# A change to a kernel

A Trainium2 kernel in raw Bass for eight cores. Each change is traced through the code before it is run; then its result is given, and at the end why.

## The inputs

From the reference program:

~~~python
kernel_name = 'mk_decoder_postln_d2_seqx_r8_d0ede3'
~~~

The reference program's inputs, by name, type and shape, before any split over the cores:

~~~text
x: float32 [16, 64, 512]
ctx_4096: float32 [16, 64, 512]
L0_attn_weight_qkv: float32 [6144, 512]
L0_attn_weight_proj: float32 [512, 4096]
L0_xattn_Wq: float32 [512, 512]
L0_xattn_bq: float32 [512]
L0_xattn_Wk: float32 [512, 512]
L0_xattn_bk: float32 [512]
L0_xattn_Wv: float32 [512, 512]
L0_xattn_bv: float32 [512]
L0_xattn_interference: float32 [16, 4, 4]
L0_xattn_amp: float32 [1]
L0_xattn_Wo: float32 [512, 512]
L0_xattn_bo: float32 [512]
L0_ffn_W_base: float32 [512, 512]
L0_ffn_b_base: float32 [512]
L0_ffn_W_router: float32 [8, 512]
L0_ffn_b_router: float32 [8]
L0_ffn_lora_A: float32 [8, 512, 16]
L0_ffn_lora_B: float32 [8, 16, 512]
L1_attn_Wq: float32 [4096, 512]
L1_attn_Wk: float32 [1024, 512]
L1_attn_Wv: float32 [1024, 512]
L1_attn_Wo: float32 [512, 4096]
L1_xattn_Wq: float32 [512, 512]
L1_xattn_bq: float32 [512]
L1_xattn_Wk: float32 [512, 128]
L1_xattn_bk: float32 [128]
L1_xattn_Wv: float32 [512, 128]
L1_xattn_bv: float32 [128]
L1_xattn_Wo: float32 [512, 512]
L1_xattn_bo: float32 [512]
L1_ffn_router_w: float32 [512, 16]
L1_ffn_router_b: float32 [16]
L1_ffn_router_bias: float32 [16]
L1_ffn_ew1: float32 [16, 512, 128]
L1_ffn_eb1: float32 [16, 128]
L1_ffn_ew2: float32 [16, 512, 128]
L1_ffn_eb2: float32 [16, 128]
L1_ffn_ew3: float32 [16, 128, 512]
L1_ffn_eb3: float32 [16, 512]
L1_ffn_sw1: float32 [512, 256]
L1_ffn_sb1: float32 [256]
L1_ffn_sw2: float32 [512, 256]
L1_ffn_sb2: float32 [256]
L1_ffn_sw3: float32 [256, 512]
L1_ffn_sb3: float32 [512]
~~~

## The kernel

This version passes the check below. Parts that the changes do not touch are left out, as marked.

~~~python
from contextlib import ExitStack
import numpy as np
import concourse.bass as bass
from concourse import mybir
F32 = mybir.dt.float32
F32R = mybir.dt.float32r
ALU = mybir.AluOpType
ACT = mybir.ActivationFunctionType
AX = mybir.AxisListType
CORES = 8
P = 128
SEQ_A, SEQ_B, DM = 16, 64, 512
BATCHES = SEQ_A // CORES
KC = DM // P
GROUPS, QPG, HD = 8, 4, 128
HEADS = GROUPS * QPG
SB = SEQ_B
# ... lines 18 to 30 left out
def wait(engine, semaphore, value):
    if value > 0:
        engine.wait_ge(semaphore, value)
# ... lines 34 to 41 left out
class WeightStream:
# ... lines 43 to 72 left out
    def high(self, act, n):
# ... lines 74 to 77 left out
        self.nc.scalar.copy(self.w_hi[:, m % SPLIT_SLOTS, 0:w], self.raw[:, n % RAW_SLOTS, 0:w]).then_inc(self.hi_done, 1)
# ... lines 79 to 83 left out
    def ready(self, pe, n):
        if n in self.split_at:
            pe.wait_ge(self.lo_done, self.split_at[n] + 1)
        else:
            self.arrived(pe, n)
# ... lines 89 to 91 left out
    def columns(self, n, start, stop):
        return self.raw[:, n % RAW_SLOTS, start:stop]
class Core:
    def __init__(self, nc, ctx, d):
        self.nc, self.d = nc, d
        sb = lambda name, shape, dt=F32: ctx.enter_context(nc.sbuf_tensor(name, shape, dt))
        self.stream = WeightStream(nc, ctx, d["weights"])
        self.x = sb("x", [P, DM])
        self.xT = sb("xT", [P, KC, P])
        self.ident = sb("ident", [P, P])
        self.ctx_raw = sb("ctx_raw", [P, KC, P])
        self.bank = ctx.enter_context(nc.psum_tensor("banks", [P, 8, 512], F32))
        self.sem = lambda name: nc.alloc_semaphore(name=name)
        self.norm_semaphores = [self.sem("norm_" + name) for name in Norm.NAMES]
        self.cross_semaphores = [self.sem("cross_" + name) for name in CrossAttention.NAMES]
        self.still = sb("still", [P, P])
# ... lines 108 to 112 left out
    def project(self, pe, out, blocks, n, start=True, stop=True, source=None, chunks=range(KC)):
        x = self.xT if source is None else source
        per_block = KC // len(blocks)
        for k in chunks:
            if k % per_block == 0:
                self.stream.ready(pe, blocks[k // per_block])
            col = k % per_block * n
            mm = pe.matmul(out, x[:, k, :], self.stream.columns(blocks[k // per_block], col, col + n),
                           start=start and k == 0, stop=stop and k == KC - 1, skip_group_check=True)
        return mm
# ... lines 123 to 127 left out
class Norm:
    CHAIN = 6
    HALF = DM // 2
    NAMES = ("step", "dev_done", "normed", "turned", "x_front_done", "x_back_done")
    def __init__(self, core, ctx, name, i, out_bank, turn_banks, out_done):
        self.core, self.nc, self.i = core, core.nc, i
        sb = lambda n, shape: ctx.enter_context(core.nc.sbuf_tensor(f"{name}_{n}", shape, F32))
# ... lines 135 to 140 left out
    def rows(self, dve):
# ... lines 142 to 147 left out
        nc.vector.tensor_scalar(self.neg_half[:], self.mv[:, 1:2], -0.5, -0.5 * EPS, ALU.mult, ALU.add).then_inc(self.step, 1)
        dve.wait_ge(self.dev_done, self.i + 1)
        nc.vector.reciprocal(self.rstd[:], self.dev[:]).then_inc(self.step, 1)
# ... lines 151 to 154 left out
        nc.vector.scalar_tensor_tensor(out=self.rstd[:], in0=self.newton[:], scalar=1.5, in1=self.rstd[:],
                                       op0=ALU.add, op1=ALU.mult).then_inc(self.step, 1)
# ... lines 157 to 161 left out
    def root(self, act, after=None):
# ... lines 163 to 168 left out
    def turn(self, pe):
        for h in range(2):
            pe.wait_ge(self.normed, 2 * self.i + h + 1)
            for k in range(KC // 2):
                col = h * self.HALF + k * P
                mm = pe.transpose(self.turn_banks[h][:, k * P:(k + 1) * P], self.core.x[:, col:col + P], self.core.ident[:])
            mm.then_inc(self.turned, 1)
    def front(self, act):
        act.wait_ge(self.turned, 2 * self.i + 1)
        self.nc.scalar.copy(self.halves(self.core.xT, 0), self.turn_banks[0]).then_inc(self.x_front_done, 1)
    def back(self, dve):
        dve.wait_ge(self.turned, 2 * self.i + 2)
        self.nc.vector.tensor_copy(self.halves(self.core.xT, 1), self.turn_banks[1]).then_inc(self.x_back_done, 1)
    def ready(self, pe):
        pe.wait_ge(self.x_front_done, self.i + 1)
        pe.wait_ge(self.x_back_done, self.i + 1)
class Constants:
    def __init__(self, core, ctx, name, widths, rows={}):
        self.d = {n: core.d[f"{name}_{n}"] for n in widths}
        self.rows = rows
# ... lines 189 to 199 left out
class ColumnAttention:
    def __init__(self, core, ctx):
        self.core, self.nc = core, core.nc
        sb = lambda name, shape, dt=F32, where=ctx: where.enter_context(core.nc.sbuf_tensor(f"l0a_{name}", shape, dt))
# ... lines 204 to 207 left out
        self.top, self.total, self.inv = [sb(n, [P, QUARTERS, QUARTER_PAIRS]) for n in ("top", "total", "inv")]
# ... lines 209 to 225 left out
        self.wq, self.wk = {}, {}
# ... lines 227 to 234 left out
        self.rows = [block(BLOCK, (self.averaged[5], 2 * (i + 1))) for i in range(JS // 2)]
        self.wv, self.wo = [], {}
# ... lines 237 to 243 left out
    def sync(self, sp):
        core, d = self.core, self.core.d
        sp.dma_start(core.xT[:].rearrange("p k n -> p (k n)"), d["xqT"]).then_inc(self.xq_loaded, 16)
# ... lines 247 to 249 left out
        sp.dma_start(core.ident[:], d["ident"]).then_inc(core.ident_loaded, 16)
# ... lines 251 to 253 left out
        sp.dma_start(core.ctx_raw[:].rearrange("p k n -> p (k n)"), d["ctxT"]).then_inc(core.ctx_loaded, 16)
    def prob_bank(self, q):
        return (4, 5, 0, 1)[q]
    def tensor(self, pe):
        core, bank, stream = self.core, self.core.bank, self.core.stream
        def query(g):
            wait(pe, self.qT_lo_done, g - 1)
            per_block = KC // len(self.wq[g])
            for k in range(KC):
# ... lines 263 to 265 left out
                for h in range(QPG):
                    col = k % per_block * DM + h * HD
                    mm = pe.matmul(bank[:, g % 2, h * P:(h + 1) * P], stream.columns(n, col, col + HD), core.xT[:, k, :],
                                   start=k == 0 and h == 0, stop=k == KC - 1, skip_group_check=True)
            mm.then_inc(self.q_done, 1)
        def absorb(g):
            pe.wait_ge(self.qT_lo_done, g + 1)
            stream.ready(pe, self.wk[g // 2])
            for c in range(KC):
                wait(pe, (self.qk_even_done, self.qk_odd_done)[c % 2], 2 * (g - 1) + c // 2 + 1)
                col = g % 2 * DM + c * P
                w_hi, w_lo = stream.halves(self.wk[g // 2], col, col + P)
                three_pass(pe, bank[:, 4 + c, :], w_hi, w_lo, self.qT_hi[:, g % 2], self.qT_lo[:, g % 2], True, True).then_inc(self.absorbed, 1)
        def scores(q, j):
            wait(pe, self.masked, q - 1)
# ... lines 281 to 289 left out
        def turn_scores(q):
# ... lines 291 to 293 left out
            wait(pe, self.shifted, q - 1)
# ... lines 295 to 297 left out
        def turn_probs(q):
            pe.wait_ge(self.prob_ready, q + 1)
# ... lines 300 to 303 left out
        def average(j):
# ... lines 305 to 308 left out
            for c in (2, 3, 0, 1):
                for r in range(2):
                    b, rows = 4 + 2 * (c // 2) + r, slice(64 * r, 64 * (r + 1))
                    if c % 2 == 0:
                        wait(pe, self.u_back_done if c == 2 else self.u_front_done, 2 * (j - 1) + r + 1)
                    col = j % 2 * DM + c * P
                    mm = pe.matmul(bank[:, b, c % 2 * 2 * P:(c % 2 + 1) * 2 * P], stream.columns(self.rows[j // 2], col, col + P)[rows],
                                   self.pbd[rows, j].rearrange("p i n -> p (i n)"), start=True, stop=True,
                                   skip_group_check=True, tile_position=(64 * r, 0))
                    if c % 2 == 1:
                        mm.then_inc(self.averaged[b], 1)
        def values(g):
            wait(pe, self.o_lo_done, g - 1)
            if g % 2 == 0:
                stream.ready(pe, self.wv[g // 2])
            for n, k in enumerate((2, 3, 0, 1)):
                if g == 0 and k % 2 == 0:
                    pe.wait_ge(self.u_back_done if k == 2 else self.u_front_done, 2 * JS)
                col = g % 2 * DM + k * P
# ... lines 328 to 387 left out
    def next_outputs(self, g):
        blocks = [n for pair in self.wo.values() for n in pair]
        return blocks[2:3] if g == 0 else blocks[2 * g + 1:2 * g + 3]
    def scalar(self, act):
        nc, bank, stream = self.nc, self.core.bank, self.core.stream
        def read_absorbed(g):
            for c in (1, 3):
                act.wait_ge(self.absorbed, KC * g + c + 1)
                nc.scalar.copy(*self.absorbed_keys(g, c)).then_inc(self.qk_odd_done, 1)
        for g in range(GROUPS):
            act.wait_ge(self.q_done, g + 1)
            wait(act, self.absorbed, KC * (g - 1))
            nc.scalar.copy(self.qT_hi[:, g % 2], bank[:, g % 2, :]).then_inc(self.qT_hi_done, 1)
# ... lines 401 to 408 left out
        def read_probs(q):
            act.wait_ge(self.prob_turned, q + 1)
            nc.scalar.copy(*self.diagonal(q, 0))
            nc.scalar.copy(*self.diagonal(q, 1)).then_inc(self.pbd_front_done, 1)
        def read_averages(j):
            for r in range(2):
                act.wait_ge(self.averaged[4 + r], j + 1)
                nc.scalar.copy(*self.averages(j, 0, r)).then_inc(self.u_front_done, 1)
# ... lines 417 to 429 left out
        for g in range(GROUPS):
            act.wait_ge(self.o_done, g + 1)
            wait(act, self.out_done, 2 * (g - 1))
            nc.scalar.copy(*self.by_row(self.oT_hi, g)).then_inc(self.o_hi_done, 1)
# ... lines 434 to 436 left out
        nc, bank, stream = self.nc, self.core.bank, self.core.stream
# ... lines 438 to 451 left out
    def vector_softmax(self, dve):
        nc, bank = self.nc, self.core.bank
        def mask_scores(q):
            dve.wait_ge(self.scores_done, q + 1)
            wait(dve, self.scores_turned, q - 1)
            nc.vector.tensor_tensor(self.sT[:, q % 2], bank[:, q % 2, 0:2 * P].rearrange("p (j n) -> p j n", j=2),
                                    bcast(self.mask[:], 1, 2), ALU.add).then_inc(self.masked, 1)
# ... lines 459 to 464 left out
        def row_totals(q):
            dve.wait_ge(self.exp_done, q + 1)
            nc.vector.tensor_reduce(self.total[:, q], self.prob[:, q], AX.X, ALU.add).then_inc(self.total_done, 1)
            dve.wait_ge(self.total_done, q + 1)
            nc.vector.reciprocal(self.inv[:, q], self.total[:, q]).then_inc(self.inv_done, 1)
# ... lines 470 to 502 left out
        nc, stream = self.nc, self.core.stream
# ... lines 504 to 511 left out
    def gpsimd(self, pool):
        nc = self.nc
        nc.gpsimd.memset(self.core.eps[:], EPS).then_inc(self.core.eps_set, 1)
        nc.gpsimd.memset(self.pbd[:], 0.0).then_inc(self.zeroed, 1)
        for q in range(QUARTERS):
# ... lines 517 to 524 stand in the diff
    def __init__(self, core, ctx, name, mixed, before, small, mix=None):
        self.core, self.nc, self.mixed, self.before, self.small, self.mix = core, core.nc, mixed, before, small, mix
        self.unit_rows = 32 if mixed else 64
        self.places = 0 if mixed else 4
        self.W, self.U, self.D = DM // self.unit_rows // 2, P // self.unit_rows, 8 if mixed else 16
        if mixed:
            self.D = 1
# ... lines 532 to 538 stand in the diff
        self.Vmask = sb("Vmask", [P, 2, 2 * DM + 5 * self.D])
        self.prob = sb("prob", [P, 4, 8, SB])
        self.probT = sb("probT", [P, 2, 4, P])
        self.top, self.total, self.inv = [sb(n, [P, 4, 8]) for n in ("top", "total", "inv")]
        self.oT = sb("oT", [P, KC, P])
        self.row_mask, self.unit_mask, self.bo = small["row_mask"], small["unit_mask"], small["bo"]
        self.biases = small["biases"][:].rearrange("p (i c) -> p i c", i=3)
        if mixed:
# ... lines 547 to 554 stand in the diff
        self.once, self.past, self.norm = (1, 0, 0) if mixed else (2, DM // 32 // 2, 3)
        block = core.stream.block
        self.wk = [block(BLOCK, (self.k_done, self.once)) for _ in range(2)]
        self.wv = [block(BLOCK, (self.v_done, self.once)) for _ in range(2)] if mixed else [block(KC * P, (self.v_done, self.once))]
        self.wq = [block(BLOCK, (self.q_done, self.once)) for _ in range(2)]
        self.wo = [block(BLOCK, (self.out_done, self.once)) for _ in range(2)]
# ... lines 561 to 578 stand in the diff
        pe.wait_ge(self.kT_done, self.once)
        for c in range(KC):
            mm = pe.matmul(bank[:, 0, c * P:(c + 1) * P], self.mix[:, c, :], self.KT[:, c, :], start=True, stop=True, skip_group_check=True)
        mm.then_inc(self.k_mixed, 1)
    def mix_values(self, pe):
        bank = self.core.bank
        pe.wait_ge(self.vT_done, self.once)
# ... lines 586 to 595 stand in the diff
        def scores(w):
            wait(pe, self.shifted, self.past + w - 3)
            pe.wait_ge(self.q_ready, self.places + w // 2 + 1)
            for i in range(2):
                place, _, c = self.unit(w, i)
                for b in range(2):
                    mm = pe.matmul(bank[b * SB:(b + 1) * SB, w % 4, i * 4 * SB:(i + 1) * 4 * SB],
                                   self.Qunit[:, c, place, b * SB:(b + 1) * SB], self.Kmask[:, c, :, b * SB:(b + 1) * SB],
                                   start=True, stop=True, skip_group_check=True)
            mm.then_inc(self.scores_done, 1)
        def turn_probs(w):
            pe.wait_ge(self.prob_ready, self.past + w + 1)
            wait(pe, self.probT_ready, self.past + w)
            for i in range(4):
                mm = pe.transpose(pP[:, i * P:(i + 1) * P], self.prob[:, w % 4, 2 * i:2 * i + 2, :].rearrange("p a b -> p (a b)"), core.ident[:])
            mm.then_inc(self.prob_turned, 1)
        def attend(w):
            pe.wait_ge(self.probT_ready, self.past + w + 1)
            if w == 0:
                pe.wait_ge(self.v_masked, self.once)
            for i in range(2):
                _, r, c = self.unit(w, i)
                for b in range(2):
                    for pair in range(2):
                        col = pair * DM + c * P
                        mm = pe.matmul(pO[r, c, b * SB:(b + 1) * SB], self.Vmask[:, b, col + r.start:col + r.stop],
# ... lines 622 to 636 stand in the diff
            mm.then_inc(self.q_mixed, 1)
        pe.wait_ge(self.k_ready, self.once)
        pe.wait_ge(self.qT_done, self.once)
        for w in range(3):
            scores(w)
            if w == 0 and self.mixed:
# ... lines 643 to 650 left out
                attend(w - 1)
        attend(self.W - 1)
        pe.wait_ge(self.q_ready, self.places + self.U)
        pe.wait_ge(self.x_biased, self.once)
# ... lines 655 to 669 stand in the diff
        if self.mixed:
            act.wait_ge(self.k_mixed, self.once)
            keys = bank[:, 0, :].rearrange("p (c n) -> p c n", c=KC)
        else:
            act.wait_ge(self.kT_done, self.once)
            keys = self.KT[:]
        for m in range(4):
            ins = nc.scalar.activation(self.Kmask[:, :, m, :], keys, ACT.Copy, scale=self.row_mask[:, m:m + 1])
        ins.then_inc(self.k_ready, 1)
# ... lines 679 to 685 stand in the diff
        ins.then_inc(self.v_masked, 1)
    def masked_v(self, b, m2):
        D, width = self.D, DM + 2 * self.D
        rows = self.Vmask[m2 * SB:(m2 + 1) * SB, b, D * m2:D * m2 + 2 * width]
        to = rows.rearrange("p (pair q) -> p pair q", pair=2)[:, :, 0:DM].rearrange("p pair (k r) -> p pair k r", r=4 * D)
        if self.mixed:
            v = self.core.bank[b * SB:(b + 1) * SB, 6, :]
            src = v.rearrange("p (k pair m d) -> p pair k m d", pair=2, m=2, d=D)[:, :, :, m2]
        else:
            v = self.v_rows[b * SB:(b + 1) * SB, 0:P]
            src = v.rearrange("p (k d) -> p k d", d=D).unsqueeze(1).broadcast_to([SB, 2, P // D, D])
# ... lines 697 to 704 stand in the diff
        def read_probT(w):
            act.wait_ge(self.prob_turned, self.past + w + 1)
            wait(act, self.av_done, self.past + w - 1)
            nc.scalar.copy(self.probT[:, w % 2].rearrange("p i n -> p (i n)"), bank[:, 4, :]).then_inc(self.probT_ready, 1)
        def exponent(w):
            act.wait_ge(self.shifted, self.past + w + 1)
# ... lines 711 to 715 left out
            if w + 3 < self.W:
                exponent(w + 3)
        act.wait_ge(self.av_done, self.past + self.W)
        nc.scalar.copy(self.oT[:].rearrange("p c n -> p (c n)"), bank[:, 6, :]).then_inc(self.o_done, 1)
# ... lines 720 to 730 stand in the diff
        if self.mixed:
            nc.vector.tensor_scalar(self.inter, self.inter, self.amp[:, 0:1], 0.1, ALU.mult, ALU.mult).then_inc(self.mix_step, 1)
            dve.wait_ge(self.mix_step, 1)
            for c in range(KC):
                nc.vector.tensor_tensor(self.mix[:, c, :].rearrange("p (h j) -> p h j", j=4), bcast(self.same[:], 2, 4),
                                        bcast(self.inter[:, c], 1, 32), ALU.mult).then_inc(self.mix_step, 1)
                dve.wait_ge(self.mix_step, 2 + 2 * c)
                nc.vector.tensor_tensor(self.mix[:, c, :], self.mix[:, c, :], core.ident[:], ALU.add).then_inc(self.mix_step, 1)
    def add_bias(self, to, b, i):
        return self.nc.vector.tensor_tensor(to[:], self.core.bank[:, b, :].rearrange("p (c n) -> p c n", c=KC),
# ... lines 741 to 751 stand in the diff
            dve.wait_ge(self.qT_done, self.once)
            queries = self.QT[:]
        for place in range(self.U):
            nc.vector.tensor_scalar(self.Qunit[:, :, place, :], queries, self.unit_mask[:, place:place + 1], None,
                                    ALU.mult).then_inc(self.q_ready, 1)
        def soften(ahead, behind):
            if ahead is not None:
                scores = bank[:, ahead % 4, :].rearrange("p (u k) -> p u k", u=8)
                dve.wait_ge(self.scores_done, self.past + ahead + 1)
                nc.vector.tensor_reduce(self.top[:, ahead % 4], scores, AX.X, ALU.max).then_inc(self.top_done, 1)
# ... lines 762 to 776 stand in the diff
        nc, core, stream = self.nc, self.core, self.core.stream
        pool.wait_ge(*self.before)
        nc.gpsimd.memset(self.Vmask[:], 0.0).then_inc(self.zeroed, 1)
        pool.wait_ge(*self.small.loaded)
        pool.wait_ge(*norm_before.rows_turned)
        nc.gpsimd.tensor_tensor(core.x[:], core.x[:], self.bo[:], ALU.add).then_inc(self.x_biased, 1)
        for w in range(self.W):
            pool.wait_ge(self.inv_done, self.past + w + 1)
            nc.gpsimd.tensor_tensor(self.prob[:, w % 4], self.prob[:, w % 4], bcast(self.inv[:, w % 4], 2, SB),
                                    ALU.mult).then_inc(self.prob_ready, 1)
class LowRankExperts:
    def __init__(self, core, ctx, name, before, small):
        self.core, self.nc, self.before, self.small = core, core.nc, before, small
        sb = lambda n, shape, dt=F32: ctx.enter_context(core.nc.sbuf_tensor(f"{name}_{n}", shape, dt))
# ... lines 791 to 803 left out
    def tensor(self, pe):
        core, bank, stream = self.core, self.core.bank, self.core.stream
        core.project(pe, bank[:, 0, 0:2 * P], self.w_low, 2 * P).then_inc(self.low_rank_done, 1)
        core.project(pe, bank[:, 7, :], self.w_base, DM, stop=False).then_inc(self.base_done, 1)
# ... lines 808 to 810 left out
        pe.transpose(bank[:, 1, 0:P], self.hw[:], core.ident[:]).then_inc(self.hw_turned, 1)
        pe.wait_ge(self.hwT_done, 1)
        stream.ready(pe, self.w_up)
        pe.matmul(bank[:, 7, :], self.hwT[:], stream.columns(self.w_up, 0, DM), start=False, stop=True,
                  skip_group_check=True).then_inc(self.out_done, 1)
    def scalar(self, act):
        nc, bank = self.nc, self.core.bank
        act.wait_ge(self.hw_turned, 1)
        nc.scalar.copy(self.hwT[:], bank[:, 1, 0:P]).then_inc(self.hwT_done, 1)
    def vector(self, dve):
        nc, bank = self.nc, self.core.bank
# ... lines 822 to 827 left out
        link(1, nc.vector.tensor_tensor(self.z[:], logits, self.router_bias[:], ALU.add))
        link(2, nc.vector.max(self.top[:], self.z[:]))
        link(3, nc.vector.tensor_scalar(self.run[:, 0:1], self.top[:, 0:1], -1.0, None, ALU.add))
        for k in range(1, E0):
            link(k + 3, nc.vector.tensor_tensor(self.run[:, k:k + 1], self.run[:, k - 1:k], self.top[:, k:k + 1], ALU.add))
# ... lines 833 to 837 left out
    def gpsimd(self, pool, norm_before):
        nc, core = self.nc, self.core
        pool.wait_ge(*self.small.loaded)
        pool.wait_ge(*norm_before.rows_turned)
        nc.gpsimd.tensor_tensor(core.x[:], core.x[:], self.base_bias[:], ALU.add).then_inc(self.x_biased, 1)
class RowAttention:
    NQK = (QPG + 1) * P
    def __init__(self, core, ctx, before, small):
        self.core, self.nc, self.before, self.small = core, core.nc, before, small
        sb = lambda name, shape, dt=F32: ctx.enter_context(core.nc.sbuf_tensor(f"l1a_{name}", shape, dt))
# ... lines 848 to 853 left out
        self.top, self.total, self.inv = [sb(n, [P, 2, QPG]) for n in ("top", "total", "inv")]
# ... lines 855 to 862 left out
        self.wq, self.wkv, self.wo = {}, {}, {}
# ... lines 864 to 873 left out
    def tensor(self, pe, cross):
        core, bank, stream = self.core, self.core.bank, self.core.stream
        def project(g):
            to, n = self.projected(g), self.NQK
            before = {1: 0, 2: 1}.get(g, g)
            wait(pe, self.rope_read, before)
            wait(pe, self.v_done, before)
            for k in range(KC):
                if k % 2 == 0:
                    stream.ready(pe, self.wq[g][k // 2])
                for h in range(QPG):
                    col = k % 2 * DM + h * HD
                    mm = pe.matmul(to[:, h * P:(h + 1) * P], stream.columns(self.wq[g][k // 2], col, col + HD), core.xT[:, k, :],
                                   start=k == 0 and h == 0, stop=k == KC - 1, skip_group_check=True)
                if k % 2 == 1:
                    mm.then_inc(self.wq_used, 1)
            stream.ready(pe, self.wkv[g])
            for k in range(KC):
                col = k * 2 * HD
                pe.matmul(to[:, n - P:n], stream.columns(self.wkv[g], col, col + HD), core.xT[:, k, :],
                          start=k == 0, stop=k == KC - 1, skip_group_check=True)
                mm = pe.matmul(to[:, n:n + HD], core.xT[:, k, :], stream.columns(self.wkv[g], col + HD, col + 2 * HD),
                               start=False, stop=k == KC - 1, skip_group_check=True)
            mm.then_inc(self.proj_done, 1)
        def scores(g):
            pe.wait_ge(self.rope_done, g + 1)
            wait(pe, self.shifted, g)
            pe.matmul(bank[:, 4, 0:QPG * SB].rearrange("p (h n) -> p h n", h=QPG), self.ident_r[:], bcast(self.mask_r[:], 1, QPG),
                      start=True, stop=False, skip_group_check=True)
            for h in range(QPG):
                for b in range(2):
                    mm = pe.matmul(bank[b * SB:(b + 1) * SB, 4, h * SB:(h + 1) * SB],
                                   self.qkT[:, g % 2, h * P + b * SB:h * P + (b + 1) * SB],
                                   self.qkT[:, g % 2, QPG * P + b * SB:QPG * P + (b + 1) * SB],
                                   start=False, stop=h == QPG - 1, skip_group_check=True)
            mm.then_inc(self.scores_done, 1)
        def turn_probs(g):
            pe.wait_ge(self.prob_ready, g + 1)
            wait(pe, self.probT_done, g)
            for j in range(2):
                mm = pe.transpose(bank[:, 5, j * P:(j + 1) * P], self.prob[:, g % 2, 2 * j:2 * j + 2, :].rearrange("p a b -> p (a b)"),
                                  core.ident[:])
            mm.then_inc(self.prob_turned, 1)
        def attend(g):
            pe.wait_ge(self.probT_done, g + 1)
            pe.wait_ge(self.v_done, max(g + 1, 2))
            wait(pe, self.o_lo_done, g)
            for b in range(2):
                for odd in range(2):
                    rows = slice(odd * SB, (odd + 1) * SB)
                    to = bank[:, 2 + odd, 0:2 * P].rearrange("p (j b n) -> p j b n", j=2, b=2)[:, :, b, :]
                    mm = pe.matmul(to, self.v[rows, g % 3, odd ^ b, :], self.probT[rows, g % 2, :, b * SB:(b + 1) * SB],
                                   start=b == 0, stop=True, skip_group_check=True, tile_position=(odd * SB, 0))
                    if b == 1:
                        mm.then_inc(self.av_done, 1)
        def output(g, halves=range(2)):
            pe.wait_ge(self.o_lo_done, g + 1)
            for half in halves:
                stream.ready(pe, self.wo[g][half])
# ... lines 933 to 937 left out
        project(0)
        project(1)
        pe.wait_ge(self.mask_rounded, 1)
        for g in range(GROUPS):
            scores(g)
            if g + 2 < GROUPS:
                project(g + 2)
            elif g + 2 == GROUPS:
                pe.wait_ge(self.rope_read, GROUPS)
                pe.wait_ge(self.v_done, GROUPS)
                cross.project_keys(pe)
# ... lines 949 to 952 left out
            if g == GROUPS - 1:
                output(g - 1, [1])
                cross.project_values(pe)
# ... lines 956 to 963 stand in the diff
    def scalar(self, act, cross):
        nc, bank, stream = self.nc, self.core.bank, self.core.stream
        def read_v(g):
            act.wait_ge(self.rope_read, g + 1)
            wait(act, self.av_done, 2 * (g - 2))
            v = self.projected(g)[:, self.NQK:self.NQK + HD]
            nc.scalar.copy(self.v[:, g % 3, 0, :], v)
            nc.scalar.copy(self.v[0:SB, g % 3, 1, :], v[SB:P])
            nc.scalar.copy(self.v[SB:P, g % 3, 1, :], v[0:SB]).then_inc(self.v_done, 1)
        def read_attended(g):
            act.wait_ge(self.av_done, 2 * (g + 1))
            wait(act, self.out_done, 2 * (g - 1))
            nc.scalar.copy(*self.attended(self.oT_hi, g)).then_inc(self.o_hi_done, 1)
        act.wait_ge(*self.small.loaded)
        nc.scalar.copy(self.mask_r[:], self.small["mask"][:])
        nc.scalar.copy(self.ident_r[:], self.core.ident[:]).then_inc(self.mask_rounded, 1)
        read_v(0)
        read_v(1)
        for g in range(GROUPS):
            if g > 0:
                read_attended(g - 1)
            act.wait_ge(self.shifted, g + 1)
# ... lines 986 to 993 stand in the diff
            if g + 2 < GROUPS:
                read_v(g + 2)
        read_attended(GROUPS - 1)
    def attended(self, oT, g):
        return oT[:, g % 2].rearrange("p (j o) n -> p o j n", o=2), self.core.bank[:, 2:4, 0:2 * P].rearrange("p o (j n) -> p o j n", j=2)
    def vector(self, dve, cross):
        nc, bank, stream = self.nc, self.core.bank, self.core.stream
        mid, times = HD // 2, 2 * (QPG + 1)
        def rope(g):
            dve.wait_ge(self.proj_done, g + 1)
            wait(dve, self.rope_done, g - 1)
# ... lines 1005 to 1016 left out
        for g in range(GROUPS):
# ... lines 1018 to 1023 left out
            wait(dve, self.prob_turned, g - 1)
            nc.vector.tensor_tensor(self.prob[:, g % 2], scores, bcast(self.top[:, g % 2], 2, SB), ALU.subtract).then_inc(self.shifted, 1)
            dve.wait_ge(self.exp_done, g + 1)
            nc.vector.tensor_reduce(self.total[:, g % 2], self.prob[:, g % 2], AX.X, ALU.add).then_inc(self.total_done, 1)
            dve.wait_ge(self.total_done, g + 1)
            wait(dve, self.prob_ready, g - 1)
            nc.vector.reciprocal(self.inv[:, g % 2], self.total[:, g % 2]).then_inc(self.inv_done, 1)
# ... lines 1031 to 1035 left out
    def gpsimd(self, pool):
        nc = self.nc
        def rope_add(g):
            pool.wait_ge(self.rope_read, g + 1)
            wait(pool, self.scores_done, g - 1)
            nc.gpsimd.tensor_tensor(self.qkT[:, g % 2], self.by_cos[:, g % 2], self.by_sin[:, g % 2], ALU.add).then_inc(self.rope_done, 1)
        rope_add(0)
        rope_add(1)
        for g in range(GROUPS):
            pool.wait_ge(self.inv_done, g + 1)
            nc.gpsimd.tensor_tensor(self.prob[:, g % 2], self.prob[:, g % 2], bcast(self.inv[:, g % 2], 2, SB),
                                    ALU.mult).then_inc(self.prob_ready, 1)
            if g + 2 < GROUPS:
                rope_add(g + 2)
class RoutedExperts:
    STEPS = 1 + E1 // QUAD
    def __init__(self, core, ctx, name, before, small):
        self.core, self.nc, self.before, self.small = core, core.nc, before, small
        sb = lambda n, shape, dt=F32: ctx.enter_context(core.nc.sbuf_tensor(f"{name}_{n}", shape, dt))
# ... lines 1055 to 1077 left out
    def columns(self, s):
        return (slice(0, 2 * P), 2 * P) if s == 0 else (slice(2 * P + (s - 1) * DM, 2 * P + s * DM), DM)
    def tensor(self, pe):
        core, bank, stream = self.core, self.core.bank, self.core.stream
        def hidden(s):
            wait(pe, self.a1_done, s - 1)
            wait(pe, self.a2_done, s - 1)
            if s == 0:
                core.project(pe, bank[:, 0, :], self.w12[0], DM).then_inc(self.h_done, 2)
            else:
                core.project(pe, bank[:, s % 2, :], self.w12[s][0:2], DM).then_inc(self.h_done, 1)
                core.project(pe, bank[:, 2 + s % 2, :], self.w12[s][2:4], DM).then_inc(self.h_done, 1)
        def turn_hidden(s):
            pe.wait_ge(self.hid_done, s + 1)
            wait(pe, self.hT_done, s - 1)
# ... lines 1093 to 1105 left out
        core.project(pe, bank[:, 6, 0:P], self.wr, P).then_inc(self.r_done, 1)
# ... lines 1107 to 1109 left out
        for s in range(self.STEPS):
# ... lines 1111 to 1114 left out
            if s == 0:
# ... lines 1116 to 1118 left out
                pe.transpose(bank[0:E1, 6, P:2 * P], self.gate[:], core.ident[:]).then_inc(self.gate_turned, 1)
# ... lines 1120 to 1123 left out
    def scalar(self, act):
        nc, bank = self.nc, self.core.bank
        act.wait_ge(self.step, 3)
        nc.scalar.activation(self.score[:], self.score[:], ACT.Exp).then_inc(self.exp_done, 1)
        for s in range(self.STEPS):
# ... lines 1129 to 1132 left out
            wait(act, self.y_done, s - 1)
            nc.scalar.copy(self.hT[:, s % 2, 0:n], bank[:, 4 + s % 2, 0:n]).then_inc(self.hT_done, 1)
            if s == 1:
                act.wait_ge(self.gate_turned, 1)
                nc.scalar.copy(self.gateT[:], bank[0:E1, 6, P:2 * P]).then_inc(self.gateT_read, 1)
    def vector(self, dve):
        nc, bank = self.nc, self.core.bank
# ... lines 1140 to 1152 left out
        def biased(s):
            col, n = self.columns(s)
            h1, h2 = (bank[:, 0, 0:n], bank[:, 0, n:2 * n]) if s == 0 else (bank[:, s % 2, :], bank[:, 2 + s % 2, :])
            dve.wait_ge(self.h_done, 2 * s + 2)
            wait(dve, self.hid_done, s - 1)
            nc.vector.tensor_tensor(self.a1[:, s % 2, 0:n], h1, self.b1[:, col], ALU.add).then_inc(self.a1_done, 1)
            nc.vector.tensor_tensor(self.a2[:, s % 2, 0:n], h2, self.b2[:, col], ALU.add).then_inc(self.a2_done, 1)
        def product(s):
            dve.wait_ge(self.silu_done, s + 1)
            dve.wait_ge(self.a2_done, s + 1)
            wait(dve, self.h_turned, s - 1)
# ... lines 1164 to 1190 left out
        link(nc.vector.tensor_tensor(grouped(self.masked), grouped(self.masked), bcast(self.gmax[:], 2, E1 // G1), ALU.add))
# ... lines 1192 to 1199 left out
    def gpsimd(self, pool, norm_before):
        nc, core = self.nc, self.core
        pool.wait_ge(*self.small.loaded)
        pool.wait_ge(*norm_before.rows_turned)
        nc.gpsimd.tensor_tensor(core.x[:], core.x[:], self.sb3[:], ALU.add).then_inc(self.x_biased, 1)
def build(nc, d, out):
    with ExitStack() as ctx:
        core = Core(nc, ctx, d)
        cross_widths = {"biases": 3 * KC, "row_mask": 4, "bo": DM}
        small_x0 = Constants(core, ctx, "x0", {**cross_widths, "unit_mask": 4, "inter": KC * 4, "amp": 1, "same": 32})
        mix = ctx.enter_context(nc.sbuf_tensor("x0_mix", [P, KC, P], F32))
# ... lines 1211 to 1215 left out
        small_x1 = Constants(core, ctx, "x1", {**cross_widths, "unit_mask": 2, "v_bias": P})
        small_f1 = Constants(core, ctx, "f1", {"b1": 2 * P + E1 * P, "b2": 2 * P + E1 * P, "b3": DM, "sb3": DM, "r_bias": E1,
                                               "s_bias": E1, "before": E1 * E1}, rows={"b3": E1})
        with ExitStack() as c1:
            cross0 = CrossAttention(core, c1, "x0", True, attn0.last, small_x0, mix)
        norm_x0 = Norm(core, ctx, "norm_x0", 1, 7, (5, 6), cross0.last)
        with ExitStack() as c2:
            ffn0 = LowRankExperts(core, c2, "f0", cross0.last, small_f0)
# ... lines 1224 to 1234 left out
        stream = core.stream
        with nc.Block() as block:
# ... lines 1237 to 1252 left out
            @block.tensor
            def _(pe):
                attn0.tensor(pe)
                cross0.project_keys(pe)
# ... lines 1257 to 1263 stand in the diff
                norm_x0.turn(pe)
                core.busy(pe, 0, 3)
                norm_x0.ready(pe)
                ffn0.tensor(pe)
                core.busy(pe, 4, 11)
                norm_f0.turn(pe)
                core.busy(pe, 4, 3)
                norm_f0.ready(pe)
                attn1.tensor(pe, cross1)
                core.busy(pe, 2, 11)
                norm_a1.turn(pe)
                core.busy(pe, 2, 3)
                norm_a1.ready(pe)
                cross1.tensor(pe)
                core.busy(pe, 0, 11)
                norm_x1.turn(pe)
                core.busy(pe, 0, 3)
                norm_x1.ready(pe)
                ffn1.tensor(pe)
            @block.scalar
# ... lines 1284 to 1292 stand in the diff
                ffn0.scalar(act)
                norm_f0.root(act, ACT.Exp)
                norm_f0.front(act)
# ... lines 1296 to 1306 left out
            def _(dve):
                attn0.vector_queries(dve)
                attn0.vector_softmax(dve)
                cross0.build_mix(dve)
                attn0.vector_values(dve)
                norm_a0.rows(dve)
                norm_a0.back(dve)
                cross0.vector_context(dve)
                cross0.vector(dve)
                norm_x0.rows(dve)
                norm_x0.back(dve)
                ffn0.vector(dve)
                norm_f0.rows(dve)
# ... lines 1320 to 1322 left out
                norm_a1.rows(dve)
                norm_a1.back(dve)
                cross1.vector(dve)
                norm_x1.rows(dve)
                norm_x1.back(dve)
                ffn1.vector(dve)
                norm_f1.rows(dve)
            @block.gpsimd
            def _(pool):
                attn0.gpsimd(pool)
                cross0.gpsimd(pool, norm_a0)
# ... lines 1334 to 1348 left out
def _weight_blocks(n):
    blocks = []
    w = n["L0_attn_weight_qkv"].reshape(GROUPS, QPG + 2, HD, DM)
    for g in range(GROUPS):
        if g == 0:
            blocks += np.split(w[g, 0:QPG].reshape(DM, DM).T, KC)
            continue
        queries = _halves(w[g, 0:QPG].reshape(DM, DM).T)
        blocks += [queries[0], side(w[g - 1, QPG], w[g, QPG]), queries[1]] if g % 2 else queries
# ... lines 1358 to 1366 left out
def _later_blocks(n):
    blocks = []
# ... lines 1369 to 1401 left out
def _constants():
# ... lines 1403 to 1405 left out
    inv = 1.0 / 500000.0 ** (np.arange(0, HD, 2, dtype=np.float32) / HD)
# ... lines 1407 to 1464 left out
def kernel(**inputs):
# ... lines 1466 to 1474 left out
    rows = [res["out_0_dram"].reshape(BATCHES, SEQ_B, DM) for res in r.results]
    return np.concatenate(rows, axis=0)
~~~

## The check

Each version is built for the chip and then run in the instruction-level simulator with its race detector on. The run must end, and the outputs must be finite and agree with the reference within bounds. A version can fail by a data race, a semaphore race, a deadlock, NaN or inf, wrong values, a read of memory that it has not written, or a refusal by the build. The simulator fills memory that was never written with NaN and refuses most reads of bytes that still belong to an earlier tile.

## Change 1, to the kernel above

~~~diff
--- before.py
+++ after.py
@@ -517,8 +517,7 @@
             pool.wait_ge(self.inv_done, q + 1)
             nc.gpsimd.tensor_tensor(self.prob[:, q], self.prob[:, q], bcast(self.inv[:, q], 2, PAIR_KEYS), ALU.mult).then_inc(self.prob_ready, 1)
 class CrossAttention:
-    NAMES = ("mix_step", "k_done", "v_done", "q_done", "k_read", "v_read", "q_read", "k_turned",
-             "v_turned", "q_turned", "kT_done", "vT_done", "qT_done", "k_mixed", "v_mixed", "q_mixed", "k_ready",
+    NAMES = ("mix_step", "k_done", "v_done", "q_done", "v_read", "kT_done", "vT_done", "qT_done", "k_mixed", "v_mixed", "q_mixed", "k_ready",
              "q_ready", "zeroed", "v_masked", "scores_done", "top_done", "shifted", "exp_done", "total_done",
              "inv_done", "prob_ready", "prob_turned", "probT_ready", "av_done", "o_done", "out_done",
              "x_biased")
@@ -532,7 +531,7 @@
         self.scale = float(8 if mixed else 16) ** -0.5
         sb = lambda n, shape, dt=F32: ctx.enter_context(core.nc.sbuf_tensor(f"{name}_{n}", shape, dt))
         self.NV = DM if mixed else P
-        self.k_rows, self.v_rows, self.q_rows = [sb(n, [P, DM]) for n in ("k_rows", "v_rows", "q_rows")]
+        self.v_rows = sb("v_rows", [P, P])
         self.KT, self.VT, self.QT = [sb(n, [P, KC, P]) for n in ("KT", "VT", "QT")]
         self.Kmask = sb("Kmask", [P, KC, 4, P])
         self.Qunit = sb("Qunit", [P, KC, self.U, P])
@@ -547,8 +546,7 @@
             self.inter, self.amp, self.same = small["inter"][:].rearrange("p (c j) -> p c j", c=KC), small["amp"], small["same"]
         else:
             self.v_bias = small["v_bias"]
-        (self.mix_step, self.k_done, self.v_done, self.q_done, self.k_read, self.v_read, self.q_read,
-         self.k_turned, self.v_turned, self.q_turned, self.kT_done, self.vT_done, self.qT_done, self.k_mixed, self.v_mixed,
+        (self.mix_step, self.k_done, self.v_done, self.q_done, self.v_read, self.kT_done, self.vT_done, self.qT_done, self.k_mixed, self.v_mixed,
          self.q_mixed, self.k_ready, self.q_ready, self.zeroed, self.v_masked, self.scores_done, self.top_done, self.shifted,
          self.exp_done, self.total_done, self.inv_done, self.prob_ready, self.prob_turned, self.probT_ready, self.av_done,
          self.o_done, self.out_done, self.x_biased) = core.cross_semaphores
@@ -561,18 +559,27 @@
         self.last = (self.out_done, self.once)
     def unit(self, w, i):
         return w // 2, slice(w // 2 * self.unit_rows, (w // 2 + 1) * self.unit_rows), 2 * (w % 2) + i
+    def project_turned(self, pe, b, blocks, source, chunks=range(KC)):
+        for k in chunks:
+            if k % 2 == 0:
+                self.core.stream.ready(pe, blocks[k // 2])
+            for f in range(KC):
+                col = k % 2 * DM + f * P
+                mm = pe.matmul(self.core.bank[:, b, f * P:(f + 1) * P], self.core.stream.columns(blocks[k // 2], col, col + P),
+                               source[:, k, :], start=k == 0 and f == 0, stop=k == KC - 1, skip_group_check=True)
+        return mm
     def project_keys(self, pe):
         core = self.core
         pe.wait_ge(core.ctx_loaded, 16)
-        core.project(pe, core.bank[:, 0, :], self.wk, DM, source=core.ctx_raw).then_inc(self.k_done, 1)
+        self.project_turned(pe, 0, self.wk, core.ctx_raw).then_inc(self.k_done, 1)
     def project_values(self, pe, chunks=range(KC)):
         core, bank = self.core, self.core.bank
-        mm = core.project(pe, bank[:, 1, 0:self.NV], self.wv, self.NV, source=core.ctx_raw, chunks=chunks)
+        if self.mixed:
+            mm = self.project_turned(pe, 1, self.wv, core.ctx_raw, chunks)
+        else:
+            mm = core.project(pe, bank[:, 1, 0:self.NV], self.wv, self.NV, source=core.ctx_raw, chunks=chunks)
         if chunks[-1] == KC - 1:
             mm.then_inc(self.v_done, 1)
-    def turn_keys(self, pe):
-        pe.wait_ge(self.k_read, self.once)
-        self.turn(pe, 4, self.k_rows).then_inc(self.k_turned, 1)
     def mix_keys(self, pe):
         bank = self.core.bank
         pe.wait_ge(self.mix_step, 1 + 2 * KC)
@@ -586,10 +593,6 @@
         for c in range(KC):
             mm = pe.matmul(bank[:, 6, c * P:(c + 1) * P], self.VT[:, c, :], self.mix[:, c, :], start=True, stop=True, skip_group_check=True)
         mm.then_inc(self.v_mixed, 1)
-    def turn(self, pe, b, rows):
-        for c in range(KC):
-            mm = pe.transpose(self.core.bank[:, b, c * P:(c + 1) * P], rows[:, c * P:(c + 1) * P], self.core.ident[:])
-        return mm
     def tensor(self, pe):
         core, bank = self.core, self.core.bank
         pP, pO = bank[:, 4, :], bank[:, 6, :].rearrange("p (c n) -> p c n", c=KC)
@@ -622,15 +625,9 @@
                                        self.probT[:, w % 2, 2 * i + pair, b * SB:(b + 1) * SB],
                                        start=pair == 0, stop=pair == 1, skip_group_check=True, tile_position=(0, r.start))
             mm.then_inc(self.av_done, 1)
-        core.project(pe, bank[:, 2, :], self.wq, DM).then_inc(self.q_done, 1)
+        self.project_turned(pe, 2, self.wq, core.xT).then_inc(self.q_done, 1)
         if self.mixed:
             self.mix_keys(pe)
-        pe.wait_ge(self.kT_done, self.once)
-        pe.wait_ge(self.q_read, self.once)
-        self.turn(pe, 4, self.q_rows).then_inc(self.q_turned, 1)
-        if self.mixed:
-            pe.wait_ge(self.v_read, self.once)
-            self.turn(pe, 5, self.v_rows).then_inc(self.v_turned, 1)
             pe.wait_ge(self.qT_done, self.once)
             for c in range(KC):
                 mm = pe.matmul(bank[:, 7, c * P:(c + 1) * P], self.mix[:, c, :], self.QT[:, c, :], start=True, stop=True, skip_group_check=True)
@@ -655,15 +652,6 @@
         core.residual(pe, bank[:, 7, :], True)
         pe.wait_ge(self.o_done, self.once)
         core.project(pe, bank[:, 7, :], self.wo, DM, start=False, source=self.oT).then_inc(self.out_done, 1)
-    def scalar_keys_rows(self, act):
-        nc, bank = self.nc, self.core.bank
-        act.wait_ge(self.k_done, self.once)
-        nc.scalar.copy(self.k_rows[:], bank[:, 0, :]).then_inc(self.k_read, 1)
-    def scalar_value_rows(self, act):
-        nc, bank = self.nc, self.core.bank
-        if self.mixed:
-            act.wait_ge(self.v_done, self.once)
-            nc.scalar.copy(self.v_rows[:], bank[:, 1, :]).then_inc(self.v_read, 1)
     def scalar_keys(self, act):
         nc, bank, stream = self.nc, self.core.bank, self.core.stream
         act.wait_ge(*self.small.loaded)
@@ -679,7 +667,7 @@
     def scalar_values(self, act):
         nc = self.nc
         act.wait_ge(self.zeroed, self.once)
-        act.wait_ge(*((self.v_mixed, self.once) if self.mixed else (self.v_read, self.once)))
+        act.wait_ge(*((self.v_mixed, 1) if self.mixed else (self.v_read, 1)))
         for b in range(2):
             for m2 in range(2):
                 ins = nc.scalar.copy(*self.masked_v(b, m2))
@@ -697,8 +685,6 @@
         return to[:, :, :, 0:D], src
     def scalar(self, act):
         nc, core, bank, stream = self.nc, self.core, self.core.bank, self.core.stream
-        act.wait_ge(self.q_done, self.once)
-        nc.scalar.copy(self.q_rows[:], bank[:, 2, :]).then_inc(self.q_read, 1)
         if self.mixed:
             self.scalar_keys(act)
             self.scalar_values(act)
@@ -720,11 +706,13 @@
     def vector_context(self, dve):
         nc, bank = self.nc, self.core.bank
         dve.wait_ge(*self.small.loaded)
-        if not self.mixed:
-            dve.wait_ge(self.v_done, self.once)
-            nc.vector.tensor_tensor(self.v_rows[:, 0:P], bank[:, 1, 0:P], self.v_bias[:], ALU.add).then_inc(self.v_read, 1)
-        dve.wait_ge(self.k_turned, self.once)
-        self.add_bias(self.KT, 4, 0).then_inc(self.kT_done, 1)
+        dve.wait_ge(self.k_done, self.once)
+        self.add_bias(self.KT, 0, 0).then_inc(self.kT_done, 1)
+        dve.wait_ge(self.v_done, self.once)
+        if self.mixed:
+            self.add_bias(self.VT, 1, 1).then_inc(self.vT_done, 1)
+        else:
+            nc.vector.tensor_tensor(self.v_rows[:], bank[:, 1, 0:P], self.v_bias[:], ALU.add).then_inc(self.v_read, 1)
     def build_mix(self, dve):
         nc, core = self.nc, self.core
         dve.wait_ge(*self.small.loaded)
@@ -741,11 +729,9 @@
                                             bcast(self.biases[:, i], 2, P), ALU.add)
     def vector(self, dve):
         nc, core, bank = self.nc, self.core, self.core.bank
-        dve.wait_ge(self.q_turned, self.once)
-        self.add_bias(self.QT, 4, 2).then_inc(self.qT_done, 1)
+        dve.wait_ge(self.q_done, self.once)
+        self.add_bias(self.QT, 2, 2).then_inc(self.qT_done, 1)
         if self.mixed:
-            dve.wait_ge(self.v_turned, self.once)
-            self.add_bias(self.VT, 5, 1).then_inc(self.vT_done, 1)
             dve.wait_ge(self.q_mixed, self.once)
             queries = bank[:, 7, :].rearrange("p (c n) -> p c n", c=KC)
         else:
@@ -762,15 +748,15 @@
             if behind is not None:
                 dve.wait_ge(self.exp_done, self.past + behind + 1)
                 nc.vector.tensor_reduce(self.total[:, behind % 4], self.prob[:, behind % 4], AX.X, ALU.add).then_inc(self.total_done, 1)
+            if behind is not None:
+                dve.wait_ge(self.total_done, self.past + behind + 1)
+                wait(dve, self.prob_ready, self.past + behind - 3)
+                nc.vector.reciprocal(self.inv[:, behind % 4], self.total[:, behind % 4]).then_inc(self.inv_done, 1)
             if ahead is not None:
                 dve.wait_ge(self.top_done, self.past + ahead + 1)
                 wait(dve, self.prob_turned, self.past + ahead - 3)
                 nc.vector.tensor_tensor(self.prob[:, ahead % 4], scores, bcast(self.top[:, ahead % 4], 2, SB),
                                         ALU.subtract).then_inc(self.shifted, 1)
-            if behind is not None:
-                dve.wait_ge(self.total_done, self.past + behind + 1)
-                wait(dve, self.prob_ready, self.past + behind - 3)
-                nc.vector.reciprocal(self.inv[:, behind % 4], self.total[:, behind % 4]).then_inc(self.inv_done, 1)
         for w in range(self.W + 1):
             soften(w if w < self.W else None, w - 1 if w > 0 else None)
     def gpsimd(self, pool, norm_before):
@@ -956,8 +942,6 @@
             turn_probs(g)
             if 1 <= g < GROUPS - 1:
                 output(g - 1, [1])
-            if g == GROUPS - 1:
-                cross.turn_keys(pe)
             attend(g)
         core.busy(pe, 6, 5)
         output(GROUPS - 1)
@@ -986,8 +970,6 @@
             nc.scalar.activation(self.prob[:, g % 2], self.prob[:, g % 2], ACT.Exp, scale=float(HD) ** -0.5).then_inc(self.exp_done, 1)
             for n in self.wo[g]:
                 stream.high(act, n)
-            if g == GROUPS - 2:
-                cross.scalar_keys_rows(act)
             act.wait_ge(self.prob_turned, g + 1)
             wait(act, self.av_done, 2 * (g - 1))
             nc.scalar.copy(self.probT[:, g % 2].rearrange("p j n -> p (j n)"), bank[:, 5, 0:2 * P]).then_inc(self.probT_done, 1)
@@ -1257,7 +1239,6 @@
                 cross0.project_values(pe, range(KC // 2))
                 norm_a0.turn(pe)
                 cross0.project_values(pe, range(KC // 2, KC))
-                cross0.turn_keys(pe)
                 norm_a0.ready(pe)
                 cross0.tensor(pe)
                 core.busy(pe, 0, 11)
@@ -1284,9 +1265,7 @@
             def _(act):
                 attn0.scalar(act)
                 norm_a0.root(act, ACT.Exp)
-                cross0.scalar_keys_rows(act)
                 norm_a0.front(act)
-                cross0.scalar_value_rows(act)
                 cross0.scalar(act)
                 norm_x0.root(act)
                 norm_x0.front(act)
~~~

### Trace

1. Hunks in order.
 - `NAMES` and the unpacking drop `k_read`, `q_read`, `k_turned`, `v_turned`, `q_turned`.
 - `k_rows` and `q_rows` go. `v_rows` shrinks from `[P, DM]` to `[P, P]`.
 - New `project_turned` serves K (bank 0), mixed V (bank 1) and Q (bank 2). `turn`, `turn_keys` and the bank 4/5 transposes go.
 - PE loses its waits on `kT_done`, `q_read` and `v_read` before the transposes.
 - ACT loses the three row copies, and `scalar_values` waits for `v_mixed` or `v_read` at 1.
 - `vector_context` reads bank 0, then bank 1. `vector` reads bank 2.
 - `soften` moves the reciprocal ahead of the subtract.
 - The calls in `RowAttention` and `build` go.

2. Names. The old tuple lost five names on both sides, and the printed order matches: `mix_step, k_done, v_done, q_done, v_read, kT_done, vT_done, qT_done, k_mixed, v_mixed, q_mixed, k_ready`, then the unchanged tail. No printed line still uses a removed name.

3. Semaphore totals. Both instances share `core.cross_semaphores`, with `once` equal to 1, then 2. `k_done`, `v_done`, `q_done`, `kT_done` and `qT_done` are raised once by each instance, so 2 is reachable. Is `v_read` still raised twice? Only the non-mixed branch raises it now, so it ends at 1, and the edited `(self.v_read, 1)` asks for 1. A wait for 2 would hang, but none is printed. `v_mixed` and `vT_done` belong to the mixed instance alone, with waits of 1.

4. Arithmetic of `project_turned`. Take k=0, f=0: the stationary operand is `columns(blocks[0], 0, 128)` and the moving operand is `source[:, 0, :]`, both 128 by 128. A matmul gives `lhsT.T @ rhs`, so partitions are features and columns are tokens. For k=1, f=3, `col` is 512+384=896, stopping at 1024. For k=2 the block is `blocks[1]`, with `ready` called first. For k=3, f=3, `col` is again 896. The old `core.project` put chunk k at `k % 2 * 512` in the same two blocks. The result `[p, f, n]` is the layout that the old transpose gave to `KT`. Operands are fp32, as in the existing `query` loops.

5. Accumulation flags. Only k=0, f=0 has `start`. Does f=1 at k=0 add to stale data? The Trainium skill's PSUM page says a first matmul clears the bits of its whole bank over the quadrants written. Here M is 128, so f=1..3 find clear bits and overwrite; k=1..3 then add. No second `start` falls in the bank during the group. Mixed V is split at `range(2)` and `range(2, 4)`. The second call has k=2, so no `start` fires, and accumulation continues.

6. Could `norm_a0.turn`, between those halves, hit bank 1? Its bank arguments are left out. In the passing version bank 1 was already an open V group across the same turn, and bank 0 held K until an ACT copy that the turn did not await. Thus the unchanged call is compatible with both being held there.

7. Bank 0 in cross0. PE raises `k_done` to 1; DVE waits for it and runs `add_bias(self.KT, 0, 0)`. The next PE writer is `mix_keys`, whose `pe.wait_ge(self.kT_done, self.once)` stands before its matmuls. ACT then reads bank 0 after `k_mixed`, and `scores(0)` follows `pe.wait_ge(self.k_ready, self.once)`. Every handover has a wait.

8. Bank 1. The removed `v_read` wait guarded the old V. Who guards `scores(1)` now? PE waits for `qT_done`. DVE issues the V read in `vector_context` before the QT add in `vector`, and the PSUM page says strict FIFO, the vector page that the next op is held until the pipe empties. A held-start caveat exists, so completion deserves care. `scores(1)` also needs `q_ready`, and several DVE instructions, each behind a semaphore wait, lie between. In the non-mixed instance bank 1 is read for `v_rows`, and `scalar_values` waits for `v_read`; the same DVE chain leads to `qT_done` at 2. The bank is read before it is overwritten.

9. Bank 2. `q_done` gates `add_bias(self.QT, 2, 2)`. `scores(2)` comes after `qT_done`. In mixed mode bank 7 is written after `qT_done` and read by DVE after `q_mixed`. The residual with `start` on bank 7 waits for `q_ready` at `places + U`, hence after those reads. Banks 4 and 5 lose users only.

10. Do the bias rows match? Indices stay K 0, V 1, Q 2. Each add has one PSUM input and an SBUF `biases` input, which is legal on DVE.

11. Deadlock in cross0. DVE runs `norm_a0.rows`, `back`, then waits for `k_done` and `v_done`. PE raises `k_done`, turns, and finishes V without waiting for DVE beyond `normed`. PE `ready` needs `front` and `back`, neither behind the V wait. PE then raises `q_done`; `mix_keys` needs `mix_step` 9 from the earlier `build_mix`, and `kT_done`. ACT: `scalar_keys` needs `k_mixed`, and PE's `k_ready` wait needs only that. `mix_values` needs `vT_done`, already raised before QT. No cycle.

12. Cross1 inside attention 1. At g=6 PE waits for `rope_read` and `v_done` of 8 and writes bank 0; at g=7 it writes bank 1. The old DVE wait for `k_turned` came after `turn_probs(7)`, so `vector_context` had to follow the DVE loop; `k_done` and `v_done` arrive earlier now. Is bank 0 reused before its now later read? The turn banks of `norm_a1` are left out. Printed writers there use banks 2, 3, 4, 5, and `busy` uses 6 and 2; `cross1.tensor` writes 2 first, then bank 0 after `k_ready`. No printed line collides.

13. SBUF. Each instance shrinks by 6144-512=5632 bytes per partition, so space cannot run out. Overlap with earlier scopes: DVE's early writes of cross1, `v_rows` and `KT`, now take offsets 0 to 2560, if allocation is sequential. The old `k_rows` and `v_rows` covered 0 to 4096 and were written no later. Later buffers shift down, and the scope lines are left out, so this stays unproved. `masked_v` reads `v_rows[..., 0:P]`, exactly the new width, all written by the add.

14. `soften`. For w=0 only the subtract runs. For w=1 the reduce raises `total_done`, the wait is for `past+1`, and the reciprocal precedes the subtract of 1. For w=4, `behind`=3: `prob_ready` must be `past+0`, and the subtract needs `prob_turned` at `past+1`, fed by `inv` 0 from w=1. On the last trip w=W only the `behind` part runs. The reciprocal depends on nothing in the subtract.

15. Removed ACT copies. `scalar` now begins with `scalar_keys` in mixed mode. Its `k_mixed` wait covers bank 0. `probT` and exponent waits are unchanged.

16. Weighing. No printed line gives a fault. The riskiest new access is the late DVE read of banks 0 and 1, closed by `kT_done`/`k_ready` and by `qT_done`. What remains is the hidden turn banks of `norm_a1`, hidden waits and shifted buffer scopes. The forecast is that the version passes.

Verdict before the run: it passes the check (chance of passing: 83 in 100).

### Result

The version passed the check.

## Why change 1 passed

A near version deadlocked:

~~~text
DeadlockException: Deadlock detected!
simulate(): machine quiescent with 17 timeline(s) still parked — deadlock:
  core 0 I-2058: parked on SemWait { wait: SyncWait { sync_type: semaphore, id: 140, ant_name: Some("cross_prob_ready"), wait_mode: sem_ge_imm, wait_value: Some(9), wait_reg: None }, receive_overhead_ns: 12 }
  core 0 I-2695: parked on SemWait { wait: SyncWait { sync_type: semaphore, id: 123, ant_name: Some("cross_v_read"), wait_mode: sem_ge_imm, wait_value: Some(2), wait_reg: None }, receive_overhead_ns: 8 }
[cut]
~~~

From that version to this one:

~~~diff
--- before.py
+++ after.py
@@ -668,5 +668,5 @@
         nc = self.nc
         act.wait_ge(self.zeroed, self.once)
-        act.wait_ge(*((self.v_mixed, self.once) if self.mixed else (self.v_read, self.once)))
+        act.wait_ge(*((self.v_mixed, 1) if self.mixed else (self.v_read, 1)))
         for b in range(2):
             for m2 in range(2):
~~~

The easiest place to break was the count on `v_read`. Both instances share `core.cross_semaphores`, so `once` is 1 for the mixed layer and 2 for the other. Before the change `v_read` was raised by both: by ACT's row copy in the mixed layer and by DVE's bias add in the second. The change removes the first, so the second layer's add raises `v_read` to 1, and `scalar_values` must ask for 1. The line `(self.v_mixed, 1) if self.mixed else (self.v_read, 1)` does so.

The near version differs only there. It keeps `self.once`, and its message shows I-2695 parked on `cross_v_read` at `wait_value: Some(2)`, a count that no printed line can reach. The other named wait, I-2058 on `cross_prob_ready` at 9, is `turn_probs(0)` of the second layer, since `past` is 8 and 8+0+1 is 9. It is likely a consequence: with ACT stopped, no exponent feeds the totals, `inv_done` or Pool's multiply.

The rule, from the code and the message: a wait on a shared count can ask only for as many increments as remain. In the passing kernel before the change, the mixed layer's own increment made 2 reachable.

On a chip. No chip run of this version is shown, and a pass in the simulator leaves that open.

The trace in hindsight. The forecast was right, and step 3 decided it: it counted `v_read` down to 1, matched that to the edited wait, and said a wait for 2 would hang, as the near version did. Step 8 is false for the first layer in "several DVE instructions, each behind a semaphore wait, lie between": between the V read and the first `Qunit` product that raises `q_ready` there is one, the QT add behind `q_done`. Step 14 is loose in "For w=0 only the subtract runs": the max reduce into `top` runs before it, which does not touch the reordering. Steps 6, 12 and 13 rest on left-out lines (turn banks, the second layer's DVE order, buffer scopes). The pass settles these doubts for the simulator's check only.

To carry over. When a change removes one of the increments on a semaphore that two layers share, recount every remaining increment and compare the total with each wait, above all waits computed from a per-layer number such as `self.once`.
